# A change to a kernel

A Trainium2 kernel in raw Bass. Each change is traced through the code before it is run; then its result is given, and at the end why.

## The inputs

The reference program's inputs, by name, type and shape:

~~~text
L0_attn_a_x: float32 [4, 512, 256]
L0_attn_a_Wq: float32 [256, 1280]
L0_attn_a_Wdkv: float32 [256, 64]
L0_attn_a_Wkr: float32 [256, 64]
L0_attn_a_Wukv: float32 [64, 512]
L0_attn_a_Wo: float32 [256, 256]
L0_attn_b_residual: float32 [2, 256, 256]
L0_attn_b_W_in: float32 [256, 1344]
L0_attn_b_conv_w: float32 [768, 4]
L0_attn_b_conv_b: float32 [768]
L0_attn_b_A_log: float32 [64]
L0_attn_b_D: float32 [64]
L0_attn_b_dt_bias: float32 [64]
L0_attn_b_norm_w: float32 [512]
L0_attn_b_W_out: float32 [512, 256]
L0_attn_b_mup_vector: float32 [1344]
L0_ffn_W1: float32 [8, 256, 512]
L0_ffn_b1: float32 [8, 512]
L0_ffn_W2: float32 [8, 512, 512]
L0_ffn_b2: float32 [8, 512]
L0_ffn_W3: float32 [8, 512, 256]
L0_ffn_b3: float32 [8, 256]
L0_ffn_Wg: float32 [256, 8]
L0_ffn_bg: float32 [8]
~~~

## The kernel

This version passes the check below. Parts that the changes do not touch are left out, as marked.

~~~python
import itertools
from contextlib import ExitStack
import numpy as np
import concourse.bass as bass
from concourse import mybir
F32 = mybir.dt.float32
F16 = mybir.dt.float16
BF16 = mybir.dt.bfloat16
I32 = mybir.dt.int32
ALU = mybir.AluOpType
ACT = mybir.ActivationFunctionType
AX = mybir.AxisListType
ds = bass.ds
P = 128
B, S, D = 4, 512, 256
NT = B * S // P
# ... lines 17 to 34 left out
class Tensors:
    def __init__(self, nc, ctx, stage):
        self.nc, self.ctx, self.stage, self.sems = nc, ctx, stage, []
    def sb(self, name, shape, dt=F32):
        return self.ctx.enter_context(self.nc.sbuf_tensor(f"{self.stage}_{name}", shape, dt))
    def banks(self, n=8):
        return [self.ctx.enter_context(self.nc.psum_tensor(f"{self.stage}_bank{i}", [P, 512], F32)) for i in range(n)]
    def slab(self, name, size):
        self.sb(name + "_fit", [P, (-self.nc.sbuf_base) % 32 // 4 + 8])
        at = self.nc.sbuf_base + (-self.nc.sbuf_base) % 32
# ... lines 45 to 48 left out
    def sem(self, name):
        self.sems.append(self.ctx.enter_context(self.nc.semaphore(f"{self.stage}_{name}")))
        return self.sems[-1]
# ... lines 52 to 64 left out
def wait_alone(eng, sem, value, passed):
    eng.wait_ge(sem, value)
    eng.sem_inc(passed, 1)
class Chain:
    def __init__(self, eng, sem, passed=None):
        self.eng, self.sem, self.passed, self.base, self.n = eng, sem, passed, 0, 0
    def __call__(self, ins):
# ... lines 72 to 75 left out
        else:
            wait_alone(self.eng, self.sem, self.base + self.n, self.passed)
# ... lines 78 to 106 left out
def layer_norm_stage(nc, stage, X, XTh, XTl, identf, make_alongside):
    G = NT // TB
    with ExitStack() as ctx:
# ... lines 110 to 123 left out
        def _(dve):
            link = Chain(dve, ordered)
            def statistics(g):
# ... lines 127 to 132 left out
                dve.tensor_scalar(mv[:, tiles_of(g), 1], mv[:, tiles_of(g), 1], EPS, None, ALU.add).then_inc(var_ready, 1)
# ... lines 134 to 190 left out
        def _(pe):
            for g in range(G):
# ... lines 193 to 196 left out
                for k in range(KD):
                    for i in range(TB):
                        ins = pe.transpose(bank[g % 2 * KD + k][:, i * P:(i + 1) * P], ring[:, g % 2, i, k * P:(k + 1) * P],
                                           identf[:, :])
# ... lines 201 to 207 left out
def constants_stage(nc, x, cos, sin, X, identf, identb, upper_neg, cosT, sinT):
    with ExitStack() as ctx:
# ... lines 210 to 219 left out
        def _(pool):
            pool.memset(identf[:, :], 0.0).then_inc(cleared, 1)
            pool.memset(upper_neg[:, :], 0.0).then_inc(cleared, 1)
            pool.wait_ge(cleared, 2)
            pool.affine_select(out=identf[:, :], in_=identf[:, :], compare_op=ALU.not_equal, fill=1.0, base=0,
# ... lines 225 to 228 left out
            pool.tensor_copy(identb[:, :], identf[:, :]).then_inc(made, 1)
            pool.wait_ge(made, 3)
def attention_stage(nc, X, XTh, XTl, weights, identf, identb, upper_neg, cosT, sinT, ffn_w, split_w, nope, xn_rows):
# ... lines 232 to 235 left out
    with ExitStack() as ctx:
# ... lines 237 to 255 left out
        sem = t.sem
# ... lines 257 to 264 left out
        passed, zeros_made, rows_cleared, ones_made = sem("passed"), sem("zeros_made"), sem("rows_cleared"), sem("ones_made")
# ... lines 266 to 282 left out
        nth = {job: n for n, job in enumerate(done)}
        nth_second = {job: n for n, job in enumerate(j for j in done if j[0] != "lat")}
        turn = {job: n for n, job in enumerate(j for j in done if j[0] in ("pair", "kr"))}
# ... lines 286 to 293 left out
        def _(sp):
# ... lines 295 to 304 left out
            def put_nope(job):
# ... lines 306 to 309 left out
                for x, part in enumerate((qnh, qnl) if what == "qn" else (knh, knl)):
                    sp.dma_start(nope[what == "kn", x, :, :].rearrange("(t p) n -> p t n", p=P), part[:, :, :]).then_inc(nope_out[what], 16)
            def get_nope(job, half):
# ... lines 313 to 317 left out
                for r, x in enumerate((0, 0, 1) if what == "qn" else (0, 1, 0)):
# ... lines 319 to 322 left out
            def get_keys(b, half):
                heads = slice(half * NH // 2, (half + 1) * NH // 2)
                sp.wait_ge(rope_low, turn["kr", b] + 1)
                sp.dma_start(KB[0:DR, heads, :], krl[:, :].unsqueeze(1).broadcast_to([DR, NH // 2, S])).then_inc(nope_in[half], 16)
            def assemble(pr):
# ... lines 328 to 331 left out
                for x in range(2):
                    rows = slice(x * DR, (x + 1) * DR)
                    sp.dma_start(Q[0:DR, 2 * p + x, :, :], pair[rows, pr % 2, 0, :].unsqueeze(1).broadcast_to([DR, 2, S])
# ... lines 335 to 375 left out
        def _(pe):
# ... lines 377 to 387 left out
            def turn_output(b, k):
                for i in range(TB):
                    ins = pe.transpose(bank[k][:, i * P:(i + 1) * P], O[:, b % 2, i, k * P:(k + 1) * P], identf[:, :])
# ... lines 391 to 471 left out
            def transpose_probs(g, c):
# ... lines 473 to 477 left out
                for j in range(n // P):
                    ins = pe.transpose(bk[:, j * P:(j + 1) * P], prob[:, g % 2, at + j * P:at + (j + 1) * P], identf[:, :])
# ... lines 480 to 594 left out
        def _(dve):
# ... lines 596 to 610 left out
            def outputs(g):
                at = g % 2 * 2 * P
                return bank[7][:, at:at + TB * 2 * (DH + 1)].rearrange("p (i x d) -> p i x d", x=2, d=DH + 1)
            def invert_sums(g):
                dve.wait_ge(out_ready, g + 1)
                dve.reciprocal(rinv[:, :].unsqueeze(2), outputs(g)[:, :, 0, DH:DH + 1]).then_inc(inverted, 1)
                dve.tensor_copy(both[:, :, :], outputs(g)[:, :, 1, 0:DH]).then_inc(inverted, 1)
                dve.wait_ge(inverted, 3 * g + 2)
                dve.tensor_tensor(both[:, :, :], outputs(g)[:, :, 0, 0:DH], both[:, :, :], ALU.add).then_inc(inverted, 1)
            def normalise(g):
                b, h = divmod(g, NH)
                dve.wait_ge(inverted, 3 * g + 3)
                dve.tensor_tensor(O[:, b % 2, :, h * DH:(h + 1) * DH], both[:, :, :],
                                  rinv[:, :].unsqueeze(2).broadcast_to([P, TB, DH]), ALU.mult).then_inc(out_copied, 1)
            def drain(job, x):
# ... lines 626 to 642 left out
                elif what == "op":
                    xt = X[:, n * TB + 2 * x:n * TB + 2 * x + 2, :].rearrange("p i d -> p (i d)")
                    ins = dve.tensor_tensor(xt, bank[x][:, :], xt, ALU.add)
# ... lines 646 to 694 left out
        def _(pool):
            def sum_rope(job):
# ... lines 697 to 700 left out
                wait_alone(pool, first_drained, nth[job] + 1, passed)
                wait_alone(pool, second_drained, nth_second[job] + 1, passed)
                if r >= 2:
                    wait_alone(pool, rope_high, r - 1, passed)
                pool.tensor_tensor(rope[:, r % 2, :], turned[:, r % 2, 0, :], turned[:, r % 2, 1, :], ALU.add).then_inc(summed, 1)
            def low_rope(job):
# ... lines 707 to 710 left out
                wait_alone(pool, rope_high, r + 1, passed)
                if what == "kr":
                    if n:
                        for half in range(2):
                            wait_alone(pool, nope_in[half], HALF_IN * n, passed)
# ... lines 716 to 719 left out
            def high_piece(n):
                wait_alone(pool, piece_in[n % 2], 16 * (n // 2 + 1), passed)
                if n >= 2:
                    wait_alone(pool, piece_out[n % 2], 16 * (n // 2), passed)
                pool.tensor_copy(halves[:, n % 2, 0, :], piece[:, n % 2, :]).then_inc(piece_high, 1)
            def low_piece(n):
                wait_alone(pool, piece_high, n + 1, passed)
# ... lines 727 to 739 left out
def ffn_stage(nc, stage, ins, X, split_w, xn_rows, y_rows, row_moves, c, out):
    G, C = NT // TB, UNITS
    PAIR = TOPK * NT
    identf = c["identf"]
    with ExitStack() as ctx:
        t = Tensors(nc, ctx, stage)
        sb, sem = t.sb, t.sem
# ... lines 747 to 759 left out
        XTh, XTl = (t.at(n, [P, 2, KD, S], F16, second + i * 2 * KD * S * 2) for i, n in enumerate(("XTh", "XTl")))
# ... lines 761 to 768 left out
        tile_start, before, ones = sb("tile_start", [P, NTILE]), sb("before", [P, P], BF16), sb("ones", [P, P], BF16)
# ... lines 770 to 783 left out
        gate, total = sb("gate", [P, TOPK, NT]), sb("total", [P, NT])
# ... lines 785 to 823 left out
        def _(sp):
            sp.dma_start(wg[:, :, :], ins["L0_ffn_Wg"].rearrange("(k p) n -> p k n", p=P)).then_inc(loaded, 16)
            sp.dma_start(bg[:, :], ins["L0_ffn_bg"].unsqueeze(0).broadcast_to([P, NE])).then_inc(loaded, 16)
# ... lines 827 to 833 left out
            sp.dma_start(b3b[:, :, :], ins["L0_ffn_b3"].unsqueeze(0).broadcast_to([P, NE, D])).then_inc(biases, 16)
# ... lines 835 to 853 left out
        def _(pool):
# ... lines 855 to 900 left out
            for at, g in enumerate(BY_POOL):
                pool.wait_ge(weighed, at + 1)
                x = X[:, g * TB:(g + 1) * TB, :]
                pool.tensor_tensor(x, x, back[:, G + g, :, :], ALU.add).then_inc(summed, 1)
        @block.tensor
        def _(pe):
            def turn(g):
# ... lines 908 to 911 left out
                for k in range(KD):
                    for i in range(TB):
                        ins_ = pe.transpose(bank[g % 2 * KD + k][:, i * P:(i + 1) * P], XN[:, g * TB + i, k * P:(k + 1) * P],
                                            identf[:, :])
# ... lines 916 to 942 left out
            def transpose_in(j, par):
                pe.wait_ge(xs_loaded[par], 16 * units_of(j, par))
                for k in range(KD):
                    for a in range(units(j)):
                        at = k * width(j) + a * P
                        ins_ = pe.transpose(bank[0][:, at:at + P], xs[:, par, a, k * P:(k + 1) * P], identf[:, :])
# ... lines 949 to 1001 left out
        def _(act):
# ... lines 1003 to 1056 left out
            for g in BY_POOL:
                act.wait_ge(back_loaded[G + g], 16)
                for n in range(TB):
                    ins_ = act.activation(back[:, G + g, n, :], back[:, G + g, n, :], ACT.Copy,
                                          scale=gate[:, 1, g * TB + n:g * TB + n + 1])
# ... lines 1062 to 1069 left out
        def _(dve):
            link = Chain(dve, ordered)
            def statistics(g):
# ... lines 1073 to 1079 left out
                dve.tensor_scalar(mv[:, tiles_of, 1], mv[:, tiles_of, 1], EPS, None, ALU.add).then_inc(var_ready, 1)
# ... lines 1081 to 1110 left out
            wide = lambda a: a.unsqueeze(2).broadcast_to(grid)
            both_k = lambda a: a.unsqueeze(1).broadcast_to(two)
            dve.wait_ge(loaded, 32)
            dve.wait_ge(logits_ready, G)
            link(dve.tensor_tensor(logit[:, :, :], bank[4][:, 0:NT * NE].rearrange("p (n e) -> p n e", e=NE),
                                   bg[:, :].unsqueeze(1).broadcast_to(grid), ALU.add))
# ... lines 1117 to 1123 left out
            link(dve.scalar_tensor_tensor(rest[:, :, :], mask[:, 0, :, :], -1e30, logit[:, :, :], ALU.mult, ALU.add))
# ... lines 1125 to 1129 left out
            dve.tensor_tensor(both[:, :, :], mask[:, 0, :, :], mask[:, 1, :, :], ALU.add).then_inc(both_ready, 1)
# ... lines 1131 to 1134 left out
            link(dve.tensor_tensor_scan(flat(running), flat(keep), flat(counts), 0.0, ALU.mult, ALU.add))
            link(dve.tensor_scalar(filled_i[:, :], running[:, :, NT - 1], float(P - 1), None, ALU.add))
# ... lines 1137 to 1141 left out
            link(dve.tensor_tensor_scan(both_sizes(ends), both_sizes(apart), both_sizes(sizes), 0.0, ALU.mult, ALU.add))
            dve.tensor_tensor(running[:, :, :], running[:, :, :], counts[:, :, :], ALU.subtract)
            link(dve.scalar_tensor_tensor(ends[:, 1, :], ends[:, 0, NE - 1:NE].broadcast_to([P, NE]), float(WIDE * ST), ends[:, 1, :],
                                          ALU.max, ALU.add))
            link(dve.tensor_tensor(begin[:, :, :], ends[:, :, :], sizes[:, :, :], ALU.subtract))
            dve.tensor_tensor(jump[:, :], begin[:, 1, :], ends[:, 0, :], ALU.subtract)
            link(dve.tensor_tensor(running[:, :, :], running[:, :, :], begin[:, 0, :].unsqueeze(2).broadcast_to([P, NE, NT]), ALU.add))
            dve.wait_ge(ranks_ready, 2)
            link(dve.tensor_tensor(where[:, :, :], bank[5][:, 0:NT * NE].rearrange("p (n e) -> p n e", e=NE),
                                   running[:, :, :].rearrange("p e n -> p n e"), ALU.add))
            per_expert = lambda a: a.unsqueeze(1).broadcast_to(grid)
            link(dve.tensor_tensor(same[:, :, :], where[:, :, :], per_expert(ends[:, 0, :]), ALU.is_ge))
            link(dve.tensor_tensor(same[:, :, :], same[:, :, :], per_expert(jump[:, :]), ALU.mult))
            link(dve.tensor_tensor(where[:, :, :], where[:, :, :], same[:, :, :], ALU.add))
            link(dve.tensor_tensor(picked[:, :, :, :], mask[:, :, :, :], both_k(where[:, :, :]), ALU.mult))
            link(dve.tensor_reduce(slot_f[:, :].rearrange("p (k n) -> p k n", k=TOPK), picked[:, :, :, :], AX.X, ALU.add))
# ... lines 1158 to 1161 left out
            dve.tensor_tensor(at_col[:, :, :], cols16[:, :].unsqueeze(1).broadcast_to([P, PAIR, C]),
                              col_f[:, :].unsqueeze(2).broadcast_to([P, PAIR, C]), ALU.is_equal)
            link(dve.scalar_tensor_tensor(row_f[:, :], col_f[:, :], -float(P), slot_f[:, :], ALU.mult, ALU.add))
# ... lines 1165 to 1168 left out
            link(dve.tensor_tensor(past[:, :, :], tile_start[:, :].unsqueeze(2).broadcast_to(tiles_e),
                                   both_sizes(ends).unsqueeze(1).broadcast_to(tiles_e), ALU.is_ge))
            dve.wait_ge(index_ready, 1)
            dve.tensor_copy(from_rows[:, :], bank[7][:, 0:C]).then_inc(from_ready, 1)
            link(dve.tensor_reduce(tile_e[:, :], past[:, :, :], AX.X, ALU.add))
# ... lines 1174 to 1177 left out
            link(dve.tensor_tensor(place_f[:, :], second_f[:, :], bank[7][:, 0:C], ALU.add))
            link(dve.scalar_tensor_tensor(second_f[:, :], place_f[:, :], 0.0, spare_f[:, :], ALU.is_equal, ALU.mult))
            dve.tensor_tensor(to_rows[:, :], second_f[:, :], place_f[:, :], ALU.add).then_inc(to_ready, 1)
            dve.wait_ge(exp_ready, 1)
            dve.tensor_tensor(picked[:, :, :, :], mask[:, :, :, :], both_k(prob[:, :, :]), ALU.mult)
            link(dve.tensor_reduce(total[:, :], prob[:, :, :], AX.X, ALU.add))
            dve.reciprocal(total[:, :], total[:, :])
            link(dve.tensor_reduce(gate[:, :, :], picked[:, :, :, :], AX.X, ALU.add))
            link(dve.tensor_tensor(gate[:, :, :], gate[:, :, :], total[:, :].unsqueeze(1).broadcast_to([P, TOPK, NT]), ALU.mult))
# ... lines 1187 to 1201 left out
            def finish(j, par):
# ... lines 1203 to 1206 left out
                dve.tensor_tensor(y[:, par, 0:a, :], bank[5][:, 0:a * D].rearrange("p (a d) -> p a d", a=a),
                                  b3b[:, ds(e, 1), :].broadcast_to([P, a, D]), ALU.add).then_inc(y_ready, 1)
# ... lines 1209 to 1222 left out
            for at, (k, g) in enumerate(order):
# ... lines 1224 to 1228 left out
                for n in range(TB):
                    dve.scalar_tensor_tensor(X[:, g * TB + n, :], back[:, k * G + g, n, :], gate[:, k, g * TB + n:g * TB + n + 1],
                                             X[:, g * TB + n, :], ALU.mult, ALU.add).then_inc(added, 1)
SH, SP_, SS, SK = 64, 8, 128, 4
CH = 64
SD = SH * SP_
CONV = SD + 2 * SS
CB = CONV // P
PROJ = SD + CONV + SH
XB = SD // P
# ... lines 1239 to 1241 left out
class SsmWeights:
# ... lines 1243 to 1250 left out
    def sync(self, sp):
        ins, loaded = self.ins, self.loaded
        col = lambda name: ins["L0_attn_b_" + name].unsqueeze(1)
        sp.dma_start(self.w, ins["ssm_W_in"].rearrange("(k p) n -> p k n", p=P)).then_inc(self.w_loaded, 16)
        sp.dma_start(self.mup, ins["ssm_mup_vector"].unsqueeze(0).broadcast_to([P, PROJ])).then_inc(self.w_loaded, 16)
        for half in range(2):
            rows = slice(half * SH, (half + 1) * SH)
# ... lines 1258 to 1284 left out
def ssm_project_stage(nc, XTh, XTl, weights, outs, identf, b_rows):
    wih, wil, conv_w, conv_b, dt_bias, neg_a = weights[:-1]
    zs, skip, dtx, G, CT, FT, Etok, dec, piece = outs
    d_col = weights[-1]
    PAIRS = B // 2
    NC = PAIRS * S // CH
    ORDER = [XB, XB + 1] + list(range(XB))
    with ExitStack() as ctx:
        t = Tensors(nc, ctx, "proj")
        sb, sem = t.sb, t.sem
        taps = sb("taps", [P, 3, S])
        xc = sb("xc", [P, XB, S])
        bc = sb("bc", [P, S])
        wdh, wdl = sb("wdh", [P, KD, 3 * SH], F16), sb("wdl", [P, KD, 3 * SH], F16)
        hi16, lo16 = sb("hi16", [P, PAIRS, S], F16), sb("lo16", [P, PAIRS, S], F16)
        dtt = sb("dtt", [P, B, TB, SH])
# ... lines 1301 to 1304 left out
        three = lambda a, at: (a[:, last + at:last + at + 3, :].rearrange("p a n -> p (a n)").rearrange("p (c n) -> p c n", c=NC))
        u, e, dA, dT = two(zs, 0), two(zs, 2), two(zs, 2), two(skip, 0)
        suffix, ends, Ftok = [three(dtx, 0), three(skip, 1)], two(dtx, 0), starts[:, :]
        bank = t.banks()
        names = ("cleared wd_ready dt_psum dt_read dt_exp dt_u dt_done da_done ft_done suffix_done steps hi_done lo_done "
                 "conv_psum copied tapped silu z_psum z_done xt_psum xt_done b_psum b_done g_psum g_done "
                 "turn_psum turned pieces b_stored ordered pool_ordered passed").split()
# ... lines 1312 to 1314 left out
        half = lambda x: slice(x * CH, (x + 1) * CH)
        channels = identf[:, :].rearrange("p (g x n) -> p x g n", g=4, x=2)
        heads = identf[:, :].rearrange("p (b x h) -> p x b h", b=2, x=2)
        @block.tensor
        def _(pe):
# ... lines 1320 to 1323 left out
            for r in range(PAIRS):
                for bb in range(2):
                    b = 2 * r + bb
                    w = slice((1 - bb) * SH, (3 - bb) * SH)
# ... lines 1328 to 1339 left out
            def gate(b, c):
                pe.wait_ge(s["z_done"], b * XB + c + 1)
                for k in range(KD):
                    w = slice(c * P, (c + 1) * P)
                    ins = product3(pe, bank[3 + c % 2][:, :], (wih[:, k, w], wil[:, k, w]), (XTh[:, k, tok(b)], XTl[:, k, tok(b)]),
                                   k == 0, k == KD - 1)
                ins.then_inc(s["z_psum"], 1)
            def turn_b(b):
                pe.wait_ge(s["silu"], b * CB + 1)
                pe.wait_ge(s["g_done"], b + 1)
                for i in range(TB):
                    ins = pe.transpose(bank[7][:, i * P:(i + 1) * P], bc[:, i * P:(i + 1) * P], identf[:, :])
                ins.then_inc(s["b_psum"], 1)
            def multiply_g(b):
                pe.wait_ge(s["silu"], b * CB + 2)
                pe.wait_ge(s["b_done"], b + 1)
                for i in range(TB):
                    for par in range(2):
                        at = slice((2 * i + par) * CH, (2 * i + par + 1) * CH)
                        for x in range(2):
                            ins = pe.matmul(bank[7][half(x), at], bc[:, at], CT[:, b * TB + i, par * CH:(par + 1) * CH], start=True, stop=True)
                ins.then_inc(s["g_psum"], 1)
            def turn_x(b, late):
# ... lines 1363 to 1367 left out
                for i in (2 * late, 2 * late + 1):
                    pe.wait_ge(s["xt_done"], b * TB + i + 1)
                    for par in range(2):
                        for c in range(XB):
                            at = (par * XB + c) * CH
                            for x in range(2):
                                ins = pe.matmul(bank[5 + i % 2][half(x), at:at + CH], xc[:, c, i * P + par * CH:i * P + (par + 1) * CH],
                                                channels[:, x, :, :], start=True, stop=True)
                    ins.then_inc(s["xt_psum"], 1)
            def turn_by_heads(rows, before, chunks_read):
                pe.wait_ge(s["xt_done"], 2 + chunks_read)
                pe.wait_ge(s["turned"], before)
                for r in range(PAIRS):
                    for c in range(2 * TB):
                        for x in range(2):
                            ins = pe.matmul(bank[5 + r][half(x), c * CH:(c + 1) * CH], rows[:, r * S + c * CH:r * S + (c + 1) * CH],
                                            heads[:, x, :, :], start=True, stop=True)
                    ins.then_inc(s["turn_psum"], 1)
            def turn_carried():
                pe.wait_ge(s["turned"], PAIRS)
                for r in range(PAIRS):
                    for i in range(TB):
                        ins = pe.transpose(bank[5 + r][:, i * P:(i + 1) * P], FT[:, r, i * P:(i + 1) * P], identf[:, :])
                    ins.then_inc(s["turn_psum"], 1)
            def spread_ends(par):
                pe.wait_ge(s["turned"], (3 + par) * PAIRS)
                end = par * CH + CH - 1
                for r in range(PAIRS):
                    pe.matmul(bank[5 + r][:, :], identf[:, end:end + 1].broadcast_to([P, P]), Ftok[:, r * S:(r + 1) * S],
# ... lines 1397 to 1400 left out
            for b in range(B):
                for c in range(XB):
                    conv_block(b, c + 2)
                    gate(b, c)
# ... lines 1405 to 1429 left out
        def _(act):
# ... lines 1431 to 1459 left out
            def skipped(b, c):
# ... lines 1461 to 1465 left out
                act.activation(skip[:, b * XB + c, :], xc[:, c, :], ACT.Copy, scale=d_col[:, c:c + 1])
            def gate(b, i):
                act.wait_ge(s["z_psum"], b * TB + i + 1)
                if b == B - 1 and i == 0:
                    act.wait_ge(s["dt_done"], 1)
                if b == B - 1 and i == 2:
                    act.wait_ge(s["lo_done"], 1)
                    act.wait_ge(s["suffix_done"], 1)
                act.activation(zs[:, b * TB + i, :], bank[3 + i % 2][:, :], ACT.Silu).then_inc(s["z_done"], 1)
# ... lines 1475 to 1491 left out
            for N in range(NB):
# ... lines 1493 to 1502 left out
                if n < XB:
                    gate(b, n)
                if n == 0 and b:
                    skipped(b - 1, XB - 1)
# ... lines 1507 to 1533 left out
            skipped(B - 1, XB - 1)
# ... lines 1535 to 1538 left out
        def _(dve):
# ... lines 1540 to 1544 left out
            dve.tensor_copy(wdh[:, :, SH:2 * SH], wih[:, :, PROJ - SH:PROJ])
            dve.tensor_copy(wdl[:, :, SH:2 * SH], wil[:, :, PROJ - SH:PROJ]).then_inc(s["wd_ready"], 1)
            link(dve.memset(starts[:, :], 0.0))
            def sum_taps(b, n):
                dve.wait_ge(s["copied"], b * CB + n + 1)
                c, x, acc = ORDER[n], bank[n % 3], taps[:, n % 3, :]
                for back in range(1, SK):
                    w = conv_w[:, c, SK - 1 - back:SK - back]
                    ins = dve.scalar_tensor_tensor(acc[:, back:S], x[:, 0:S - back], w, acc[:, back:S], ALU.mult, ALU.add)
# ... lines 1554 to 1557 left out
            def softplus():
# ... lines 1559 to 1561 left out
                for term in LOG_SERIES[-2::-1]:
                    steps(dve.scalar_tensor_tensor(dT, dT, term, e, ALU.add, ALU.mult))
                    yield
                dve.wait_ge(s["dt_u"], 1)
                dve.tensor_tensor(dT, dT, u, ALU.add).then_inc(s["dt_done"], 1)
                yield
            def decays():
                first_steps = lambda a: a.rearrange("p (i n) -> p i n", n=CH)[:, :, 0:1]
# ... lines 1570 to 1574 left out
                dve.tensor_tensor_scan(FT[:, :, :].rearrange("p r n -> p (r n)"), dA, starts[:, :], 0.0, ALU.mult, ALU.add).then_inc(s["ft_done"], 1)
# ... lines 1576 to 1587 left out
        def _(pool):
            link = Chain(pool, s["pool_ordered"], s["passed"])
            pool.memset(suffix[0][:, :, CH - 1:], 1.0)
            wait_alone(pool, s["da_done"], 1, s["passed"])
            wait_alone(pool, s["turn_psum"], PAIRS, s["passed"])
            pool.memset(suffix[1][:, :, CH - 1:], 1.0)
            link(pool.tensor_copy(suffix[0][:, :, 0:CH - 1], dA.rearrange("p (c n) -> p c n", n=CH)[:, :, 1:CH]))
            for k in range(6):
                a, out = suffix[k % 2], suffix[1 - k % 2] if k < 5 else ends.rearrange("p (c n) -> p c n", n=CH)
                ins = pool.tensor_tensor(out[:, :, 0:CH], a[:, :, 0:CH], a[:, :, (1 << k):(1 << k) + CH], ALU.mult)
# ... lines 1598 to 1602 left out
            wait_alone(pool, s["turned"], PAIRS, s["passed"])
            def weigh(n):
                wait_alone(pool, s["xt_done"], n + 3, s["passed"])
                dt = dtt[:, :, :, :].rearrange("p b i h -> p (b i) h")[:, n, :]
                x = per_head(dtx[:, n, :])
                pool.tensor_tensor(x, x, dt.unsqueeze(2).broadcast_to([P, SH, SP_]), ALU.mult)
# ... lines 1609 to 1611 left out
        def _(sp):
# ... lines 1613 to 1615 left out
            def spread_halves(part, src):
                for r in range(PAIRS):
                    for bb in range(2):
                        sp.dma_start(piece[part * SH:(part + 1) * SH, 2 * r + bb, :], src[bb * SH:(bb + 1) * SH, r, :]).then_inc(s["pieces"], 16)
# ... lines 1620 to 1628 left out
def ssm_heads_stage(nc, ins, X, inputs, weights, identf, b_rows):
    zs, skip, dtx, G, CT, FT, Etok, dec, piece = inputs
    wo, ident8, picks, select, eps, windows = weights
    RING, WINDOWS, YB = 6, windows.shape[1], 3
    PAIRS_B, PAIRS_Q = SH // 2, SH // 2 // XB
    NP = B * PAIRS_B
    GROUP = 4 * SP_
    NC = 2 * TB
    with ExitStack() as ctx:
        t = Tensors(nc, ctx, "ssm")
        sb, sem = t.sb, t.sem
        L = sb("L", [P, RING - B // 2, S])
        slots = [L[:, n, :] for n in range(RING - B // 2)] + [FT[:, r, :] for r in range(B // 2)]
# ... lines 1642 to 1648 stand in the diff
        Y = ctx.enter_context(nc.psum_tensor("ssm_Y", [P, YB, NC, CH], F32))
        U = ctx.enter_context(nc.psum_tensor("ssm_U", [P, 2, S], F32))
        bank = t.banks(3)
# ... lines 1652 to 1660 stand in the diff
        loaded, hot_made, picks_made, more_picks = sem("loaded"), sem("hot_made"), sem("picks_made"), sem("more_picks")
        ident_made, cleared, eps_made, select_made = sem("ident_made"), sem("cleared"), sem("eps_made"), sem("select_made")
# ... lines 1663 to 1669 stand in the diff
        grown = U[:, :, 0:SD // 2].rearrange("p x (k n) -> p k x n", n=2 * SP_)
        by_halves = lambda a: a.rearrange("p (k x n) -> p k x n", x=2, n=2 * SP_)
        def place(m):
# ... lines 1673 to 1683 stand in the diff
        @block.sync
        def _(sp):
            def load_b(b):
                if b >= 2:
                    sp.wait_ge(upd_psum, (b - 1) * (NC - 1))
                for x in range(2):
                    sp.dma_start(Bt[half(x), b % 2, :, :], b_rows[b].rearrange("(c t) n -> t c n", t=CH)).then_inc(bt_loaded[b % 2], 16)
            load_b(0)
            sp.dma_start(wo[:, :, :], ins["ssm_W_out"].rearrange("(k p) n -> p k n", p=P)).then_inc(loaded, 16)
            sp.dma_start(norm_w[:, :], ins["ssm_norm_w"].rearrange("(c p) -> p c", p=P),
# ... lines 1694 to 1697 left out
        def _(pe):
            used = {"update": 0, "inter": 0, "decay": 0, "squares": 0, "output": 0}
            def third_free():
                pe.wait_ge(decay_kept, used["decay"])
                pe.wait_ge(ss_read, used["squares"])
                pe.wait_ge(added, used["output"])
            def fourth_free():
                pe.wait_ge(state_done, used["update"])
                pe.wait_ge(inter_read, used["inter"])
                pe.wait_ge(added, used["output"])
            def spread(p):
                b, m = divmod(p, PAIRS_B)
                if p >= 2:
                    pe.wait_ge(scan_done, p - 1)
                if p in (0, 4):
                    pe.wait_ge(picks_made, p // 4 + 1)
                if p == SH // 4:
                    pe.wait_ge(more_picks, 1)
                q, group, h = place(m)
                pe.matmul(bank[p % 2][:, :], picks[:, q * PAIRS_Q + group * 2 + h, :], piece[:, b, :], start=True, stop=True).then_inc(bc_ready, 1)
            def multiply(p):
# ... lines 1719 to 1726 stand in the diff
                    for n in range(2):
# ... lines 1728 to 1734 stand in the diff
                if c == 0:
                    pe.wait_ge(bt_loaded[b % 2], (b // 2 + 1) * 32)
                pe.wait_ge(edtx_done, b * TB + i + 1)
                fourth_free()
                for x in range(2):
                    ins = pe.matmul(U[:, x, 0:SD // 2], Bt[half(x), b % 2, c, :], edtx[half(x), (b * TB + i) % 2, par, :], start=True, stop=True)
                ins.then_inc(upd_psum, 1)
                used["update"] += 1
            def carry(b, q):
# ... lines 1744 to 1747 left out
                pe.matmul(bank[2][:, :], select[:, b % 2 * XB + q, :], FTh[:, b // 2, :], start=True, stop=False)
                pe.matmul(bank[2][:, :], select[:, b % 2 * XB + q, :], FTl[:, b // 2, :], start=False, stop=True).then_inc(decay_psum, 1)
                pe.wait_ge(state_done, (NC - 1) * (b + 1))
                fourth_free()
                for c in range(NC - 1):
                    i, par = divmod(c + 1, 2)
                    ins = pe.matmul(U[:, 1, c * CH:(c + 1) * CH], states[:, c, q * P:(q + 1) * P],
                                    CT[:, b * TB + i, par * CH:(par + 1) * CH], start=True, stop=True)
# ... lines 1756 to 1761 stand in the diff
                third_free()
                for i in range(TB):
                    ins = pe.matmul(bank[2][:, i:i + 1], square[:, b * XB + q, i * P:(i + 1) * P], ones[:, :], start=True, stop=True)
                ins.then_inc(ss_psum, 1)
                used["squares"] += 1
            def project(b, i):
                pe.wait_ge(wo_scaled, 1)
                pe.wait_ge(gated, b * XB + XB)
                if i % 2 == 0:
                    third_free() if i == 0 else fourth_free()
                for c in range(XB):
                    ins = pe.matmul((bank[2] if i < 2 else U[:, 1, :])[:, i % 2 * D:(i % 2 + 1) * D], skip[:, b * XB + c, i * P:(i + 1) * P],
                                    wo[:, c, :], start=c == 0, stop=c == XB - 1)
                ins.then_inc(out_psum, 1)
            spread(0)
            spread(1)
# ... lines 1778 to 1791 stand in the diff
                if p - TB in outputs:
                    used["output"] += 2
        @block.scalar
        def _(act):
            def window(p):
                b, m = divmod(p, PAIRS_B)
                if p >= WINDOWS:
                    act.wait_ge(y_done, (p - WINDOWS) // 2 + 1)
                q, group, h = place(m)
                at = (q * PAIRS_Q + group * 2 + h) * SP_
                chunks = dtx[:, b * TB:(b + 1) * TB, :].rearrange("p i (a d) -> p (i a) d", a=2)
                for x in range(2):
                    ins = act.activation(windows[half(x), p % WINDOWS, :, (2 * x + h) * SP_:(2 * x + h + 1) * SP_],
                                         chunks[half(x), :, at:at + SP_], ACT.Copy)
                ins.then_inc(window_done, 1)
            def keep_decay(b, q):
# ... lines 1808 to 1814 stand in the diff
                act.wait_ge(gated, n + 1)
                act.activation(square[:, n, :], skip[:, n, :], ACT.Square).then_inc(sq_done, 1)
            def root(b):
                act.wait_ge(eps_made, 1)
                act.wait_ge(ss_read, (b + 1) * XB)
                if b:
                    act.wait_ge(rstd_done, b)
                act.activation(sd[:, :], ssum[:, :], ACT.Sqrt, scale=1.0 / SD, bias=eps[:, :]).then_inc(sd_done, 1)
# ... lines 1823 to 1825 left out
            act.wait_ge(hot_made, 1)
            act.activation(pick(SH // 4, SH // 2), hot(SH // 4, SH // 2), ACT.Copy, scale=UNSCALE).then_inc(more_picks, 1)
            act.activation(FTh[:, :, :], FT[:, :, :], ACT.Copy, scale=1.0 / UNSCALE).then_inc(ft_high, 1)
            for p in range(LAST):
                if WINDOWS <= p < NP:
                    window(p)
                if p == 2:
                    for bb in range(2):
                        for x in range(2):
                            at = bb * SH + x * SH // 2
                            ins = act.activation(
                                select[:, bb * XB:(bb + 1) * XB, :].rearrange("p q (g x h r) -> p x (q g) h r", x=2, h=2, r=SP_)[:, x, :, :, :],
                                identf[:, at:at + SH // 2].rearrange("p (k h) -> p k h", h=2).unsqueeze(3).broadcast_to([P, 16, 2, SP_]),
                                ACT.Copy, scale=UNSCALE)
# ... lines 1840 to 1852 stand in the diff
                rows = slice(par * CH, (par + 1) * CH)
                dve.tensor_copy(ident8[rows, :].rearrange("p (c n) -> p c n", n=CH),
                                identf[rows, rows].unsqueeze(1).broadcast_to([CH, 2 * TB, CH])).then_inc(ident_made, 1)
            dve.tensor_scalar(pick(4, SH // 4), hot(4, SH // 4), UNSCALE, None, ALU.mult).then_inc(picks_made, 1)
            dve.memset(ones[:, :], 1.0).then_inc(ones_done, 1)
            dve.memset(ssum[:, :], 0.0).then_inc(sum_cleared, 1)
            dve.wait_ge(ident_made, 2)
# ... lines 1860 to 1862 left out
            def scale_out_weights():
                dve.wait_ge(loaded, 32)
                for c in range(XB):
                    last = dve.tensor_scalar(wo[:, c, :], wo[:, c, :], norm_w[:, c:c + 1], None, ALU.mult)
                last.then_inc(wo_scaled, 1)
            def scan(p):
                dve.wait_ge(bc_ready, p + 1)
                if p >= RING:
                    dve.wait_ge(y_done, (p - RING) // 2 + 1)
                dve.tensor_tensor_scan(slots[p % RING], bank[p % 2][:, :], ident8[:, :], 0.0, ALU.mult,
                                       ALU.add).then_inc(scan_done, 1)
            def fade(b, c):
                v = b * (NC - 1) + c
# ... lines 1876 to 1878 left out
            def take_update(b, c):
                v = b * (NC - 1) + c
                dve.wait_ge(upd_psum, v + 1)
                if c == 0:
                    if b:
                        dve.wait_ge(inter_psum, b * XB)
                    dve.tensor_copy(by_halves(states[:, 0, :]), grown).then_inc(state_done, 1)
                else:
                    dve.wait_ge(faded, b * (NC - 2) + c)
                    dve.tensor_tensor(by_halves(states[:, c, :]), by_halves(states[:, c, :]), grown, ALU.add).then_inc(state_done, 1)
            def read_inter(b, q):
                n = b * XB + q
# ... lines 1891 to 1901 stand in the diff
                dve.wait_ge(sum_cleared, b + 1)
                if q:
                    dve.wait_ge(ss_read, n)
                dve.tensor_tensor(ssum[:, :], ssum[:, :], bank[2][:, 0:TB], ALU.add).then_inc(ss_read, 1)
            def invert_root(b):
                dve.wait_ge(sd_done, b + 1)
                if b:
# ... lines 1909 to 1911 left out
            def add_output(b, half):
                dve.wait_ge(rstd_done, b + 1)
                dve.wait_ge(out_psum, TB * b + 2 * half + 2)
                for i in range(2):
                    at = 2 * half + i
                    x = X[:, b * TB + at, :]
                    ins = dve.scalar_tensor_tensor(x, (bank[2] if half == 0 else U[:, 1, :])[:, i * D:(i + 1) * D], rstd[:, at:at + 1], x, ALU.mult, ALU.add)
                ins.then_inc(added, 1)
            for p in range(LAST):
                if p < NP:
                    scan(p)
                if p == 3:
# ... lines 1924 to 1945 stand in the diff
                b = p // PAIRS_B
                wait_alone(pool, scan_done, p + 1, passed)
                pool.tensor_tensor(slots[p % RING], slots[p % RING], G[:, b, :], ALU.mult).then_inc(mult_done, 1)
            def weigh(b, i):
                n = b * TB + i
                if n >= 2:
# ... lines 1952 to 1965 stand in the diff
            weigh(0, 1)
            for p in range(LAST):
                if p < NP:
                    mult(p)
                if p + 2 in updates and updates[p + 2][1] % 2 == 0:
# ... lines 1971 to 1980 stand in the diff
        inputs = (t.sb("zs", [P, B * XB, S]), t.sb("skip", [P, B * XB, S]), t.sb("dtx", [P, NT, SD]),
                  t.sb("G", [P, B, S]), t.sb("CT", [P, NT, P]),
                  t.sb("FT", [P, B // 2, S]), t.sb("Etok", [P, B, TB, SH]), t.sb("dec", [P, B, 2 * TB - 1, SH]),
                  t.sb("piece", [2 * SH, B, S], F16))
        with ExitStack() as inner:
            t = Tensors(nc, inner, "ssmi")
            XTh, XTl = t.sb("XTh", [P, KD, B * S], F16), t.sb("XTl", [P, KD, B * S], F16)
            weights = (t.sb("wih", [P, KD, PROJ], F16), t.sb("wil", [P, KD, PROJ], F16), t.sb("conv_w", [P, CB, SK]),
                       t.sb("conv_b", [P, CB]), t.sb("dt_bias", [P, 1]), t.sb("neg_a", [P, 1]), t.sb("d_col", [P, XB]))
            scratch = inputs[0][:, 0:NT // 2, :].rearrange("p a n -> p (a n)")
            layer_norm_stage(nc, "ln2", X, XTh, XTl, c["identf"], lambda t: SsmWeights(t, ins, scratch, *weights))
            ssm_project_stage(nc, XTh, XTl, weights, inputs, c["identf"], b_rows)
        t = Tensors(nc, ctx, "ssmh")
        weights = (t.sb("wo", [P, XB, D]), t.sb("ident8", [P, S]), t.sb("picks", [P, SH // 2, P], F16),
                   t.sb("select", [P, 2 * XB, P], F16), t.sb("eps", [P, 1]), t.sb("windows", [P, 4, 2 * TB, 4 * SP_]))
        ssm_heads_stage(nc, ins, X, inputs, weights, c["identf"], b_rows)
def attention_layer(nc, ins, X, c, ffn_w, split_w, nope, xn_rows):
    with ExitStack() as ctx:
# ... lines 1999 to 2001 left out
        constants_stage(nc, ins["x"], ins["cos"], ins["sin"], X, c["identf"], identb, upper_neg, cosT, sinT)
# ... lines 2003 to 2010 left out
        layer_norm_stage(nc, "ln0", X, XTh, XTl, c["identf"], lambda t: SplitWeights(t, parts))
        attention_stage(nc, X, XTh, XTl, (wr, wt, wx, wu, wo), c["identf"], identb, upper_neg, cosT, sinT, ffn_w,
                        split_w, nope, xn_rows)
def build(nc, ins, out):
    with ExitStack() as ctx:
        t = Tensors(nc, ctx, "main")
        X = t.sb("X", [P, NT, D])
        c = {"identf": t.sb("identf", [P, P])}
# ... lines 2019 to 2024 left out
        nope = nc.dram_tensor("nope", [2, 2, NH * DH, S], F16, kind="Internal").ap()
# ... lines 2026 to 2035 left out
def attention_weights(Wq, Wdkv, Wkr, Wukv):
# ... lines 2037 to 2041 left out
    mixed = np.concatenate([nope, Wdkv, Wkr, Wkr, swap(Wkr), swap(Wkr)], axis=1)
    up = Wukv.reshape(LAT, NH, 2, DH).transpose(0, 2, 1, 3).reshape(LAT, 2 * NH * DH)
    return {"att_turned": turned, "att_mixed": mixed, "att_up": up}
def ssm_weights(W_in, conv_w, conv_b, D, norm_w, W_out, mup_vector):
    W_in, conv_w, conv_b, D, norm_w, W_out, mup_vector = (np.asarray(w) for w in (W_in, conv_w, conv_b, D, norm_w, W_out, mup_vector))
# ... lines 2047 to 2049 left out
    return {"ssm_W_in": W_in[:, proj], "ssm_mup_vector": mup_vector[proj], "ssm_conv_w": conv_w[conv], "ssm_conv_b": conv_b[conv],
            "ssm_d": np.repeat(D, SP_)[rows], "ssm_norm_w": norm_w[rows], "ssm_W_out": W_out[rows]}
# ... lines 2052 to 2055 left out
def kernel(**inputs):
# ... lines 2057 to 2061 left out
    arrays |= ssm_weights(*(inputs[f"L0_attn_b_{n}"] for n in ("W_in", "conv_w", "conv_b", "D", "norm_w", "W_out", "mup_vector")))
# ... lines 2063 to 2073 left out
~~~

## The check

Each version is built for the chip and then run in the instruction-level simulator with its race detector on. The run must end, and the outputs must be finite and agree with the reference within bounds. A version can fail by a data race, a semaphore race, a deadlock, NaN or inf, wrong values, a read of memory that it has not written, or a refusal by the build. The simulator fills memory that was never written with NaN and refuses most reads of bytes that still belong to an earlier tile.

## Change 1, to the kernel above

~~~diff
--- before.py
+++ after.py
@@ -1642,7 +1642,7 @@
         Bt = sb("Bt", [P, 2, NC, P])
         edtx, states = sb("edtx", [P, 2, 2, SD // 2]), sb("states", [P, NC - 1, SD])
         carried = sb("carried", [P, S - CH])
-        norm_w, one_hot = sb("norm_w", [P, XB]), sb("one_hot", [P, SH])
+        norm_w, one_hot = sb("norm_w", [P, XB]), carried[:, 0:SH]
         FTh, FTl = sb("FTh", [P, B // 2, S], F16), sb("FTl", [P, B // 2, S], F16)
         square, ones = zs, sb("ones", [P, 1])
         ssum, sd, rstd = sb("ssum", [P, TB]), sb("sd", [P, TB]), sb("rstd", [P, TB])
@@ -1652,9 +1652,10 @@
         bc_ready, scan_done, mult_done, window_done, y_done = (sem(n) for n in ("bc_ready", "scan_done", "mult_done",
                                                                                 "window_done", "y_done"))
         edtx_done, upd_psum, faded, state_done = (sem(n) for n in ("edtx_done", "upd_psum", "faded", "state_done"))
-        decay_psum, decay_kept, inter_psum, inter_read, mixed = (sem(n) for n in ("decay_psum", "decay_kept", "inter_psum",
-                                                                                  "inter_read", "mixed"))
-        y_read, gated, sq_done, ss_psum, ss_read = (sem(n) for n in ("y_read", "gated", "sq_done", "ss_psum", "ss_read"))
+        decay_psum, decay_kept, inter_psum, inter_read, skip_added = (sem(n) for n in ("decay_psum", "decay_kept", "inter_psum",
+                                                                                  "inter_read", "skip_added"))
+        carried_added = sem("carried_added")
+        gated, sq_done, ss_psum, ss_read = (sem(n) for n in ("gated", "sq_done", "ss_psum", "ss_read"))
         sd_done, rstd_done, out_psum, added = (sem(n) for n in ("sd_done", "rstd_done", "out_psum", "added"))
         ones_done, sum_cleared, passed = sem("ones_done"), sem("sum_cleared"), sem("passed")
         bt_loaded = [sem(f"bt_loaded{i}") for i in range(2)]
@@ -1663,7 +1664,7 @@
         ft_high, ft_low, wo_scaled = sem("ft_high"), sem("ft_low"), sem("wo_scaled")
         block = t.block()
         pick = lambda h0, h1: picks[:, h0:h1, :].rearrange("p h (a n) -> p h a n", a=2)
-        hot = lambda h0, h1: (one_hot[:, :].rearrange("p (a h) -> p h a", a=2)[:, h0:h1, :].unsqueeze(3)
+        hot = lambda h0, h1: (one_hot.rearrange("p (a h) -> p h a", a=2)[:, h0:h1, :].unsqueeze(3)
                               .broadcast_to([P, h1 - h0, 2, CH]))
         per_head = lambda a: a.rearrange("p (h q) -> p h q", q=SP_)
         wide = lambda a: a.unsqueeze(2).broadcast_to([P, SH, SP_])
@@ -1673,11 +1674,13 @@
             q, at = divmod(m, PAIRS_Q)
             return q, at // 4 * 2 + at % 2, at // 2 % 2
         updates = {c: (0, c) for c in range(NC - 1)}
-        inters = {8 + 2 * q: (0, q) for q in range(XB)}
+        inters = {at: (0, q) for q, at in enumerate((7, 10, 13, 15))}
         for b in range(1, B):
-            updates |= {PAIRS_B * (b - 1) + 17 + 2 * c: (b, c) for c in range(NC - 1)}
-            inters |= {PAIRS_B * b + 2 * q - 1: (b, q) for q in range(XB)}
-        finishes = {PAIRS_B * b + at: (b, q) for b in range(B) for q, at in enumerate((12, 20, 28, 36) if b + 1 < B else (12, 20, 28, 35))}
+            updates |= {PAIRS_B * (b - 1) + 16 + 2 * c: (b, c) for c in range(NC - 1)}
+            inters |= {PAIRS_B * b + at: (b, q) for q, at in enumerate((-2, 2, 6, 10))}
+        finishes = {PAIRS_B * b + at: (b, q) for b in range(B)
+                    for q, at in enumerate((13 if b == 0 else 11, 19, 27, 35 if b + 1 < B else 34))}
+        opens = {0: 0, 1: 1, 4: 2, 14: 3} | {PAIRS_Q * (n - 2) + 4: n for n in range(XB, B * XB)}
         outputs = {PAIRS_B * b + (42 if b + 1 < B else 41): b for b in range(B)}
         LAST = NP + 16
         half = lambda x: slice(x * CH, (x + 1) * CH)
@@ -1719,8 +1722,6 @@
                 b, m = divmod(p, PAIRS_B)
                 q, _, h = place(m)
                 at = b * XB + q
-                if m % PAIRS_Q == 0 and at >= YB:
-                    pe.wait_ge(y_read, at - YB + 1)
                 pe.wait_ge(window_done, p + 2)
                 pe.wait_ge(mult_done, p + 2)
                 for c in range(NC):
@@ -1728,7 +1729,7 @@
                         group = place(m + n)[1]
                         ins = pe.matmul(Y[group * GROUP:(group + 1) * GROUP, at % YB, c, :],
                                         windows[:, (p + n) % WINDOWS, c, :],
-                                        slots[(p + n) % RING][:, c * CH:(c + 1) * CH], start=h == 0 and c == 0, stop=h == 1 and c == NC - 1)
+                                        slots[(p + n) % RING][:, c * CH:(c + 1) * CH], start=False, stop=at > 0 and h == 1 and c == NC - 1)
                 ins.then_inc(y_done, 1)
             def update(b, c):
                 i, par = divmod(c, 2)
@@ -1756,6 +1757,16 @@
                 ins.then_inc(inter_psum, 1)
                 used["decay"] += 1
                 used["inter"] += 1
+            def open_block(n):
+                if n >= YB:
+                    pe.wait_ge(gated, n - YB + 1)
+                pe.matmul(Y[:, n % YB, :, :].rearrange("p c n -> p (c n)"), identf[:, :], skip[:, n, :], start=True,
+                          stop=False).then_inc(skip_added, 1)
+            def add_carried(b, q):
+                n = b * XB + q
+                pe.wait_ge(inter_read, n + 1)
+                pe.matmul(Y[:, n % YB, 1:, :].rearrange("p c n -> p (c n)"), identf[:, :], carried[:, :], start=False,
+                          stop=n == 0).then_inc(carried_added, 1)
             def sum_squares(b, q):
                 pe.wait_ge(ones_done, 1)
                 pe.wait_ge(sq_done, b * XB + q + 1)
@@ -1778,14 +1789,18 @@
             for p in range(LAST):
                 if p + 2 < NP:
                     spread(p + 2)
-                if 4 <= p <= NP + 2 and p % 2 == 0:
-                    multiply(p - 4)
+                if p in opens:
+                    open_block(opens[p])
+                if p - 3 in inters:
+                    add_carried(*inters[p - 3])
+                if 3 <= p <= NP + 1 and p % 2:
+                    multiply(p - 3)
                 if p in updates:
                     update(*updates[p])
                 if p in inters:
                     carry(*inters[p])
-                if p - 3 in finishes:
-                    sum_squares(*finishes[p - 3])
+                if p - 4 in finishes:
+                    sum_squares(*finishes[p - 4])
                 for i in range(TB):
                     if p - 1 - i in outputs:
                         project(outputs[p - 1 - i], i)
@@ -1808,7 +1823,7 @@
                 n = b * XB + q
                 act.wait_ge(decay_psum, n + 1)
                 if n:
-                    act.wait_ge(mixed, n)
+                    act.wait_ge(carried_added, n)
                 act.activation(carried[:, :], bank[2][:, CH:], ACT.Copy).then_inc(decay_kept, 1)
             def square_up(b, q):
                 n = b * XB + q
@@ -1840,13 +1855,13 @@
                     ins.then_inc(select_made, 1)
                 if p in inters:
                     keep_decay(*inters[p])
-                if p - 2 in finishes:
-                    square_up(*finishes[p - 2])
+                if p - 1 in finishes:
+                    square_up(*finishes[p - 1])
                 if p in outputs:
                     root(outputs[p])
         @block.vector
         def _(dve):
-            dve.tensor_tensor(one_hot[:, :], identf[:, 0:SH], identf[:, SH:], ALU.add).then_inc(hot_made, 1)
+            dve.tensor_tensor(one_hot, identf[:, 0:SH], identf[:, SH:], ALU.add).then_inc(hot_made, 1)
             dve.wait_ge(hot_made, 1)
             dve.tensor_scalar(pick(0, 4), hot(0, 4), UNSCALE, None, ALU.mult).then_inc(picks_made, 1)
             for par in range(2):
@@ -1891,11 +1906,11 @@
                 dve.wait_ge(inter_psum, n + 1)
                 dve.wait_ge(decay_kept, n + 1)
                 dve.tensor_tensor(carried[:, :], U[:, 1, 0:S - CH], carried[:, :], ALU.mult).then_inc(inter_read, 1)
-            def read_block(b, q):
+            def gate_block(b, q):
                 n = b * XB + q
                 dve.wait_ge(y_done, (b * PAIRS_B + (q + 1) * PAIRS_Q) // 2)
-                dve.wait_ge(mixed, n + 1)
-                dve.tensor_tensor(skip[:, n, :], Y[:, n % YB, :, :].rearrange("p c n -> p (c n)"), skip[:, n, :], ALU.add).then_inc(y_read, 1)
+                dve.wait_ge(carried_added, n + 1)
+                dve.tensor_tensor(skip[:, n, :], Y[:, n % YB, :, :].rearrange("p c n -> p (c n)"), zs[:, n, :], ALU.mult).then_inc(gated, 1)
             def read_squares(b, q):
                 n = b * XB + q
                 dve.wait_ge(ss_psum, n + 1)
@@ -1924,22 +1939,22 @@
                     split_decays()
                 if p == 5:
                     scale_out_weights()
+                if p - 2 in inters:
+                    read_inter(*inters[p - 2])
                 if p - 1 in updates:
                     take_update(*updates[p - 1])
                 if p in updates and updates[p][1]:
                     fade(*updates[p])
-                if p - 2 in inters:
-                    read_inter(*inters[p - 2])
                 if p in finishes:
-                    read_block(*finishes[p])
-                if p - 5 in finishes:
-                    read_squares(*finishes[p - 5])
+                    gate_block(*finishes[p])
+                if p - 6 in finishes:
+                    read_squares(*finishes[p - 6])
                 if p - 1 in outputs:
                     invert_root(outputs[p - 1])
-                if p - 4 in outputs:
-                    add_output(outputs[p - 4], 0)
-                if p - 6 in outputs:
-                    add_output(outputs[p - 6], 1)
+                if p - 3 in outputs:
+                    add_output(outputs[p - 3], 0)
+                if p - 5 in outputs:
+                    add_output(outputs[p - 5], 1)
         @block.gpsimd
         def _(pool):
             def mult(p):
@@ -1952,14 +1967,6 @@
                     wait_alone(pool, upd_psum, min((n - 2) // TB * (NC - 1) + 2 * ((n - 2) % TB) + 2, ((n - 2) // TB + 1) * (NC - 1)), passed)
                 pool.tensor_tensor(per_head(edtx[:, n % 2, :, :].rearrange("p a d -> p (a d)")), per_head(dtx[:, n, :]), wide(Etok[:, b, i, :]),
                                    ALU.mult).then_inc(edtx_done, 1)
-            def mix(b, q):
-                n = b * XB + q
-                wait_alone(pool, inter_read, n + 1, passed)
-                pool.tensor_tensor(skip[:, n, CH:], skip[:, n, CH:], carried[:, :], ALU.add).then_inc(mixed, 1)
-            def gate(b, q):
-                n = b * XB + q
-                wait_alone(pool, y_read, n + 1, passed)
-                pool.tensor_tensor(skip[:, n, :], skip[:, n, :], zs[:, n, :], ALU.mult).then_inc(gated, 1)
             pool.memset(windows[:, :, :, :], 0.0).then_inc(cleared, 1)
             pool.memset(eps[:, :], EPS).then_inc(eps_made, 1)
             weigh(0, 0)
@@ -1971,10 +1978,6 @@
                     b, c = updates[p + 2]
                     if (b, c) != (0, 0) and (b, c) != (0, 2):
                         weigh(b, c // 2)
-                if p - 3 in inters:
-                    mix(*inters[p - 3])
-                if p - 1 in finishes:
-                    gate(*finishes[p - 1])
 def ssm_layer(nc, ins, X, c, b_rows):
     with ExitStack() as ctx:
         t = Tensors(nc, ctx, "ssml")
~~~

### Trace

1. The hunks, in order.
   - `one_hot` becomes `carried[:, 0:SH]`.
   - `mixed` and `y_read` go; `skip_added` and `carried_added` come.
   - `hot` drops one index.
   - The tables `inters`, `updates`, `finishes` move, and `opens` is new.
   - `multiply` loses its `y_read` wait and uses `start=False`, with a new stop rule.
   - `open_block` and `add_carried` are new PE matmuls into `Y`.
   - The PE loop multiplies at odd p, and squares at `p - 4`.
   - `keep_decay` waits on `carried_added`; `square_up` comes at `p - 1`.
   - `read_block` becomes `gate_block` (Y times `zs` into `skip`).
   - In the DVE loop `read_inter` moves before `take_update`, and the offsets shift.
   - Pool's `mix` and `gate` are removed.

2. Constants: SD=512, XB=4, NC=8, PAIRS_B=32, PAIRS_Q=8, NP=128, LAST=144, YB=3. One Y slot is 8*64 fp32 = 2 KiB, one bank. Y 3 + U 2 + `t.banks(3)` = 8 banks, as before.

3. Does the alias destroy `one_hot` while it is still read? Writer: DVE, `then_inc(hot_made, 1)`. Readers: DVE `hot(0, 4)` and `hot(4, SH // 4)`, and ACT `hot(SH // 4, SH // 2)` after `hot_made`. The first overwrite is ACT's `keep_decay(0,0)` at p=7, behind `decay_psum` 1. PE issues that increment in `carry` at p=7, after `spread(4)` at p=2, which waits `picks_made` 2, the second DVE read. ACT's own read comes before its `window(5)`, whose `window_done` 6 PE awaits in `multiply(4)` at p=7, ahead of `carry`. Ordered. `one_hot` is now a 2-D view, and `hot` rearranges it directly.

4. PSUM bits. `open_block` writes all 128 partitions and 512 columns with `start=True`. The Trainium skill says such a matmul clears the bits of its bank in the quadrants written, then sets those it writes. So `multiply` (32-partition groups) and `add_carried` (columns 64 to 511) with `start=False` accumulate, provided the open is first on PE.
   - Block 0: open p=0, multiplies p=3,5,7,9, add p=10.
   - Block 1: open 1, multiplies 11 to 17, add 13.
   - Block 2: open 4, add 16, multiplies from 19.
   - Block 3: open 14, add 18, multiplies from 27.
   - Blocks 4 to 7: opens 20,28,36,44; adds 33,37,41,45; multiplies from 35,43,51,59. Tightest is block 7, open 44 before add 45.
   - Block 15: open 108, add 109, multiplies 123 to 129.
   Every open precedes its users.

5. Stop flags. Block 0 stops in `add_carried`, after all its multiplies. Block 1's groups 0 and 1 reach h=1 in `multiply(10)` at p=13; `add_carried(0,1)` is also at p=13 but stands earlier in the loop body. Later blocks add before their first h=1 multiply. No addition follows a stop in its group.

6. Reuse of a Y bank, now that the `y_read` wait is gone. `open_block(n)` waits `gated` n-2. Block 3 reuses slot 0 at p=14 and needs `gated` 1, given by DVE at p=13. Block 4 at 20 needs 2 (19); 5 at 28 needs 3 (27); 6 at 36 needs 4 (35); 7 at 44 needs 5 (43); 15 at 108 needs 13 (107). `gate_block` itself waits the block's last `y_done` and `carried_added, n + 1`, so DVE never reads a bank PE is still writing.

7. `skip` is read by `open_block` and overwritten by `gate_block`; nobody waits on `skip_added`. Is that a race? The gate waits `y_done`, put on a PE matmul issued after the open. The Trainium skill states that matmuls complete in program order, so the open has finished. `zs` is read by the gate and overwritten by `square_up`, which waits `gated`. `project` waits `gated` for all four blocks.

8. `carried`: ACT writes it, DVE multiplies it after `decay_kept`, PE reads it after `inter_read`, and ACT rewrites it after `carried_added, n`. The wait that Pool's `mix` supplied is replaced. `gate_block` has one PSUM tensor and one SBUF tensor, legal on DVE; the PE operands are SBUF fp32, with at most 512 output columns.

9. Deadlock around p=15 to 18, where the spacing is tightest. PE p=15 `carry(0,3)` needs `inter_read` 3, from DVE p=15, whose inputs are PE p=13 and ACT p=13. ACT's `keep_decay(0,3)` at 15 needs `carried_added` 3, from PE p=16. PE p=16: `spread(18)` needs `scan_done` 17; DVE `scan(16)` needs `y_done` 6, given at PE p=13. Then `add_carried(0,2)` passes with `inter_read` 3, and `update(1,0)` calls `fourth_free`, needing `inter_read` 4. DVE p=17 supplies it: `scan(17)` needs only `bc_ready` 18 (PE p=15), and `read_inter(0,3)` now stands before `take_update(1,0)`. It needs `decay_kept` 4, which ACT gives after PE's add at 16, ahead of the update. No cycle; the moved line is what closes it.

10. First trips: `multiply(0)` at p=3 needs `mult_done` 2 and `window_done` 2. ACT's `window(4)` needs `y_done` 1 from it; `window(8)` needs 3, from PE p=7, whose multiply needs `window_done` 6. `scan(6)` needs `y_done` 1. `carry(0,0)` at 7 needs `state_done` 7, from DVE p=7, whose update was at PE p=6. All advance.

11. Middle trip, bank 2 and U. Carries come at 30,34,38,42; squares at 31 and 39, read by DVE at 33 and 41. `third_free` at 34 needs `ss_read` 3 (33), and at 42 needs 4 (41). Root on ACT p=42 needs `ss_read` 4. Projects are at 43 to 46. Project 2 at 45 needs `inter_read` 8, from DVE 44. Outputs are added at 45 (projects 43, 44) and 47 (projects 45, 46). Squares at 47 need `added` 2, from DVE p=47, which needs only PE 46. `update(2,0)` at 48 follows.

12. `states`: `take_update(1,0)` waits `inter_psum` 4 before overwriting; its issue at DVE 17 precedes `fade(1,1)` at 18. Pool's `weigh(1,0)` at p=14 waits `upd_psum` 6, from PE p=5.

13. Last trip: `multiply(126)` p=129, gate 130 with `y_done` 64, square 131, sum 134, read 136, root 137, inverse 138, projects 138 to 141, adds 140 and 142. LAST=144 covers all.

14. Values: D-skip + Y + carried, times `zs`: the same sum, formed through identity products in fp32. Columns 0 to 63 rightly get no carried term. Every former `gated` consumer keeps its count.

15. Left-out lines, such as the beginning of `carry`, stay unseen; the printed waits suffice for the changed accesses. Riskiest is `open_block` reusing a Y bank, closed by `pe.wait_ge(gated, n - YB + 1)`; next is the wait loop at p=16, closed by `read_inter` preceding `take_update`. No fault was found, so the forecast is a pass.

Verdict before the run: it passes the check (chance of passing: 86 in 100).

### Result

The version passed the check. It also gave the right result on a Trainium2 chip.

## Why change 1 passed

A near version deadlocked:

~~~text
DeadlockException: Deadlock detected!
simulate(): machine quiescent with 18 timeline(s) still parked — deadlock:
  core 0 I-16607: parked on SemWait { wait: SyncWait { sync_type: semaphore, id: 160, ant_name: Some("ssm_upd_psum"), wait_mode: sem_ge_imm, wait_value: Some(14), wait_reg: None }, receive_overhead_ns: 0 }
  core 0 I-16893: parked on SemWait { wait: SyncWait { sync_type: semaphore, id: 158, ant_name: Some("ssm_state_done"), wait_mode: sem_ge_imm, wait_value: Some(8), wait_reg: None }, receive_overhead_ns: 12 }
[cut]
~~~

From that version to this one:

~~~diff
--- before.py
+++ after.py
@@ -1675,5 +1675,5 @@
             return q, at // 4 * 2 + at % 2, at // 2 % 2
         updates = {c: (0, c) for c in range(NC - 1)}
-        inters = {at: (0, q) for q, at in enumerate((8, 11, 14, 16))}
+        inters = {at: (0, q) for q, at in enumerate((7, 10, 13, 15))}
         for b in range(1, B):
             updates |= {PAIRS_B * (b - 1) + 16 + 2 * c: (b, c) for c in range(NC - 1)}
@@ -1730,5 +1730,5 @@
                         ins = pe.matmul(Y[group * GROUP:(group + 1) * GROUP, at % YB, c, :],
                                         windows[:, (p + n) % WINDOWS, c, :],
-                                        slots[(p + n) % RING][:, c * CH:(c + 1) * CH], start=False, stop=at > 0 and m % PAIRS_Q == PAIRS_Q - 2 and c == NC - 1)
+                                        slots[(p + n) % RING][:, c * CH:(c + 1) * CH], start=False, stop=at > 0 and h == 1 and c == NC - 1)
                 ins.then_inc(y_done, 1)
             def update(b, c):
@@ -1792,4 +1792,6 @@
                 if p in opens:
                     open_block(opens[p])
+                if p - 3 in inters:
+                    add_carried(*inters[p - 3])
                 if 3 <= p <= NP + 1 and p % 2:
                     multiply(p - 3)
@@ -1798,6 +1800,4 @@
                 if p in inters:
                     carry(*inters[p])
-                if p - 3 in inters:
-                    add_carried(*inters[p - 3])
                 if p - 4 in finishes:
                     sum_squares(*finishes[p - 4])
@@ -1940,10 +1940,10 @@
                 if p == 5:
                     scale_out_weights()
+                if p - 2 in inters:
+                    read_inter(*inters[p - 2])
                 if p - 1 in updates:
                     take_update(*updates[p - 1])
                 if p in updates and updates[p][1]:
                     fade(*updates[p])
-                if p - 2 in inters:
-                    read_inter(*inters[p - 2])
                 if p in finishes:
                     gate_block(*finishes[p])
~~~

The easiest place to break is the turn from batch 0 to batch 1, PE p=15 and 16. `fourth_free` makes PE wait for `used["update"]` and `used["inter"]`, while `take_update(1,0)` waits `inter_psum` 4, which only `carry(0,3)` gives. This rule comes from the code.

Here `inters` puts `carry(0,3)` at 15, before `update(1,0)` at 16, so its `fourth_free` needs only `state_done` 7 and `inter_read` 3.

The near version had it at 16, where `update` stands before `carry`. `carry` then needed `state_done` 8, from `take_update(1,0)`, which waited for that carry's `inter_psum`. The message fits: I-16893 waits for `ssm_state_done` 8, most likely this PE wait. I-16607, `ssm_upd_psum` 14, is likely `load_b(3)` on SP, held up behind it.

At 15 the other two moves are needed as well (not run singly). `update(1,0)` now waits `inter_read` 4. That needs `read_inter(0,3)` before `take_update(1,0)` at DVE p=17. It also needs `add_carried(0,2)` before the update at PE p=16, because `keep_decay(0,3)` waits `carried_added` 3.

The trace in hindsight. The forecast was right. Step 9 decided it: it looked at the right place and showed the add and the read ahead of their blockers. It did not say that `carry(0,3)` at 15 avoids `state_done` 8; step 12 named the `inter_psum` 4 wait only as protection of `states`.

False: step 9, "`scan(17)` needs only `bc_ready` 18": it also waits `y_done` 6, met at PE p=13. Step 11, "which needs only PE 46": `add_output` also waits `rstd_done` 1.

The result settles the alias of `one_hot` (step 3), the accumulation flags (steps 4 and 5) and the wait loops, as far as these runs go. Step 15 admits that the beginning of `carry` is left out.

To carry over. When a schedule table moves work on an engine whose waits count work issued so far, recompute those counts at the boundary between batches, and follow each wait to its increment through the order inside one loop trip on every engine.
